# A change to a kernel

A Trainium2 kernel in Tile for eight cores. Each change is traced through the code before it is run; then its result is given, and at the end why.

## The kernel

This version passes the check below.

~~~python
import numpy as np
from concourse import bass, mybir
from concourse.libnrt import (
    PhysicalAddress,
    get_dma_mask_from_physical,
    logical_to_physical_core_id,
)
from concourse.masks import make_identity
BF = mybir.dt.bfloat16
F32 = mybir.dt.float32
ACT = mybir.ActivationFunctionType
ALU = mybir.AluOpType
AX = mybir.AxisListType
PE, POOL = mybir.EngineType.PE, mybir.EngineType.Pool
B, C, T = 8, 128, 256
NH, KC = 16, 8
SCALE = 1.0 / np.sqrt(KC)
E, M = 32, 176
NG, EG = 4, 8
NJ = EG * M // 128
EPS = 1e-5
def input_shard_spec():
    core = ("core_a", "core_b", "hbm")
    return {"x": (core, None, None), "ctx_2048": (core, None, None)}
def kernel(tc, ins, outs):
    nc = tc.nc
    out = outs[0]
    with (
        nc.allow_non_contiguous_dma("bias columns"),
        tc.sbuf_pool(name="const", bufs=1) as const,
        tc.sbuf_pool(name="wts", bufs=1) as wts,
        tc.sbuf_pool(name="work", bufs=1) as work,
        tc.sbuf_pool(name="rot", bufs=3) as rot,
        tc.psum_pool(name="psb", bufs=5) as psb,
        tc.psum_pool(name="psm", bufs=2) as psm,
        tc.psum_pool(name="psa", bufs=1) as psa,
    ):
        nc.scalar.preload_act_table_set("natural_log_exp_and_others")
        eps_c = const.tile([128, 1], F32, name="eps_c")
        nc.gpsimd.memset(eps_c[:], EPS)
        x_sb = work.tile([128, T], BF, name="x_sb")
        c_sb = work.tile([128, T], BF, name="c_sb")
        w4 = work.tile([128, 4, 128], BF, name="w4")
        nc.sync.dma_start(out=x_sb[:], in_=ins["x"][0])
        nc.scalar.dma_start(out=c_sb[:], in_=ins["ctx_2048"][0])
        nc.sync.dma_start(out=w4[:, 0, :], in_=ins["L0_xattn_Wk"][:, :])
        nc.scalar.dma_start(out=w4[:, 1, :], in_=ins["L0_xattn_Wq"][:, :])
        nc.gpsimd.dma_start(out=w4[:, 2, :], in_=ins["L0_xattn_Wv"][:, :])
        nc.gpsimd.dma_start(out=w4[:, 3, :], in_=ins["L0_xattn_Wo"][:, :])
        bcol = work.tile([128, 4], BF, name="bcol")
        for i, nm in enumerate(("bk", "bq", "bv", "bo")):
            eng = (nc.sync, nc.scalar)[i % 2]
            eng.dma_start(out=bcol[:, i : i + 1], in_=ins["L0_xattn_" + nm][:, None])
        gts = work.tile([128, 2], BF, name="gts")
        nc.gpsimd.dma_start(out=gts[:, 0:1], in_=ins["g_xattn"][None, :].to_broadcast((128, 1)))
        nc.gpsimd.dma_start(out=gts[:, 1:2], in_=ins["g_ffn"][None, :].to_broadcast((128, 1)))
        cb_b = work.tile([128, E], BF, name="cb_b")
        nc.gpsimd.dma_start(out=cb_b[:], in_=ins["L0_ffn_corr_bias"][None, :].to_broadcast((128, E)))
        wr_b = work.tile([128, 2, E], BF, name="wr_b")
        nc.gpsimd.dma_start(out=wr_b[:], in_=ins["L0_ffn_w_router"].rearrange("(p k) e -> p k e", k=2))
        shg = wts.tile([128, 2, 352], BF, name="shg")
        shu = wts.tile([128, 2, 352], BF, name="shu")
        shd = wts.tile([88, 4, 256], BF, name="shd")
        nc.sync.dma_start(out=shg[:], in_=ins["L0_ffn_sh_gate_w"].rearrange("(p k) m -> p k m", k=2))
        nc.sync.dma_start(out=shu[:], in_=ins["L0_ffn_sh_up_w"].rearrange("(p k) m -> p k m", k=2))
        gw, uw, dw = [], [], []
        for g in range(NG):
            gw.append(wts.tile([128, 2, EG, M], BF, name=f"gw{g}"))
            uw.append(wts.tile([128, 2, EG, M], BF, name=f"uw{g}"))
            dw.append(wts.tile([128, NJ, 256], BF, name=f"dw{g}"))
        for g in range(NG):
            es = slice(g * EG, (g + 1) * EG)
            nc.sync.dma_start(out=gw[g][:], in_=ins["L0_ffn_gate_w"][es].rearrange("e (p k) m -> p k e m", k=2))
            nc.sync.dma_start(out=uw[g][:], in_=ins["L0_ffn_up_w"][es].rearrange("e (p k) m -> p k e m", k=2))
            if g == 0:
                nc.sync.dma_start(out=shd[:], in_=ins["L0_ffn_sh_down_w"].rearrange("(p j) h -> p j h", j=4))
            nc.sync.dma_start(
                out=dw[g][:],
                in_=ins["L0_ffn_down_w"][es].rearrange("e m h -> (e m) h").rearrange("(p j) h -> p j h", j=NJ),
            )
        ident = const.tile([128, 128], BF, name="ident")
        identf = const.tile([128, 128], F32, name="identf")
        make_identity(nc, ident[:])
        make_identity(nc, identf[:])
        mask = const.tile([128, 4], F32, name="mask")
        nc.vector.reduce_sum(
            out=mask[:], in_=ident[:].rearrange("p (i j r) -> p j i r", i=4, j=4, r=8), axis=AX.XY
        )
        bkm = const.tile([128, 4], F32, name="bkm")
        nc.vector.tensor_scalar(out=bkm[:], in0=mask[:], scalar1=bcol[:, 0:1], scalar2=None, op0=ALU.mult)
        tg = const.tile([128, 2], F32, name="tg")
        nc.scalar.activation(tg[:], gts[:], ACT.Exp, scale=2.0)
        nc.vector.tensor_scalar(out=tg[:], in0=tg[:], scalar1=1.0, scalar2=None, op0=ALU.add)
        nc.vector.reciprocal(out=tg[:], in_=tg[:])
        nc.vector.tensor_scalar(out=tg[:], in0=tg[:], scalar1=-2.0, scalar2=1.0, op0=ALU.mult, op1=ALU.add)
        def layernorm_stats(src, nm):
            st = work.tile([128, 6], F32, name=nm + "st")
            mv = work.tile([128, 2], F32, name=nm + "mv")
            rs = work.tile([128, 1], F32, name=nm + "rs")
            nc.vector.bn_stats(out=st[:], in_=src)
            nc.vector.bn_aggr(out=mv[:], in_=st[:])
            nc.scalar.activation(rs[:], mv[:, 1:2], ACT.Ln, bias=eps_c[:])
            nc.scalar.activation(rs[:], rs[:], ACT.Exp, scale=-0.5)
            return mv, rs
        mv1, rs1 = layernorm_stats(x_sb[:], "l1")
        xn = work.tile([128, T], BF, name="xn")
        nc.vector.tensor_scalar(
            out=xn[:], in0=x_sb[:], scalar1=mv1[:, 0:1], scalar2=rs1[:], op0=ALU.subtract, op1=ALU.mult
        )
        wT_ps = psm.tile([128, 4, 128], BF, name="wT_ps", tag="m")
        wT = work.tile([128, 4, 128], BF, name="wT")
        for i in range(4):
            nc.tensor.transpose(wT_ps[:, i, :], w4[:, i, :], ident[:])
        nc.vector.tensor_copy(out=wT[:, 0:2, :], in_=wT_ps[:, 0:2, :])
        nc.scalar.copy(out=wT[:, 2:4, :], in_=wT_ps[:, 2:4, :])
        k_ps = psm.tile([128, T], F32, name="k_ps", tag="m")
        nc.tensor.matmul(k_ps[:], wT[:, 0, :], c_sb[:], start=True, stop=True)
        km = work.tile([128, 4, T], BF, name="km")
        for j in range(4):
            nc.scalar.activation(
                km[:, j, :], k_ps[:], ACT.Identity, scale=mask[:, j : j + 1], bias=bkm[:, j : j + 1]
            )
        q_ps = psm.tile([128, T], F32, name="q_ps", tag="m")
        nc.tensor.matmul(q_ps[:], wT[:, 1, :], xn[:], start=True, stop=True)
        q = work.tile([128, T], BF, name="q")
        nc.vector.tensor_scalar(out=q[:], in0=q_ps[:], scalar1=bcol[:, 1:2], scalar2=None, op0=ALU.add)
        va = work.tile([128, 2, NH, KC + 1], BF, name="va")
        nc.gpsimd.memset(va[:], 1.0)
        v_ps = psm.tile([128, 2, 128], F32, name="v_ps", tag="m")
        for s in range(2):
            nc.tensor.matmul(v_ps[:, s, :], c_sb[:, s * 128 : (s + 1) * 128], wT[:, 2, :], start=True, stop=True)
        for s in range(2):
            nc.vector.tensor_copy(
                out=va[:, s, :, 0:KC], in_=v_ps[:, s, :].rearrange("p (h k) -> p h k", h=NH)
            )
        bo_ps = psm.tile([128, 1], F32, name="bo_ps", tag="m")
        nc.tensor.matmul(bo_ps[:], wT[:, 3, :], bcol[:, 2:3], start=True, stop=True)
        boe = work.tile([128, 1], F32, name="boe")
        nc.vector.tensor_scalar(
            out=boe[:], in0=bo_ps[:], scalar1=bcol[:, 3:4], scalar2=None, op0=ALU.add
        )
        boe2 = work.tile([128, 1], F32, name="boe2")
        nc.vector.tensor_tensor(out=boe2[:], in0=boe[:], in1=tg[:, 0:1], op=ALU.mult)
        xb = work.tile([128, T], F32, name="xb")
        nc.vector.tensor_scalar(out=xb[:], in0=x_sb[:], scalar1=boe2[:], scalar2=None, op0=ALU.add)
        pT = work.tile([128, 2, NH, T], BF, name="pT")
        o_ps = psa.tile([128, 2, NH, KC + 1], F32, name="o_ps", tag="acc")
        for jp in range(2):
            for s in range(2):
                for i in range(4):
                    sc = psb.tile([128, 2, T], F32, name="sc", tag="b")
                    for jj in range(2):
                        j = jp * 2 + jj
                        nc.tensor.matmul(
                            sc[:, jj, :],
                            km[32 * i : 32 * i + 32, j, s * 128 : (s + 1) * 128],
                            q[32 * i : 32 * i + 32, :],
                            start=True,
                            stop=True,
                        )
                    h0 = 4 * i + 2 * jp
                    nc.scalar.activation(pT[:, s, h0 : h0 + 2, :], sc[:], ACT.Exp, scale=float(SCALE))
            for i in range(4):
                for h in range(4 * i + 2 * jp, 4 * i + 2 * jp + 2):
                    for tt in range(2):
                        for s in range(2):
                            nc.tensor.matmul(
                                o_ps[:, tt, h, :],
                                pT[:, s, h, tt * 128 : (tt + 1) * 128],
                                va[:, s, h, :],
                                start=(s == 0),
                                stop=(s == 1),
                            )
        rec = work.tile([128, 2, NH], F32, name="rec")
        nc.vector.reciprocal(out=rec[:], in_=o_ps[:, :, :, KC])
        o_sb = work.tile([128, 2, NH, KC], BF, name="o_sb")
        for tt in range(2):
            nc.vector.tensor_tensor(
                out=o_sb[:, tt], in0=o_ps[:, tt, :, 0:KC],
                in1=rec[:, tt, :, None].to_broadcast((128, NH, KC)), op=ALU.mult,
            )
        oT_ps = psm.tile([128, 2, 128], BF, name="oT_ps", tag="m")
        for tt in range(2):
            nc.tensor.transpose(oT_ps[:, tt, :], o_sb[:, tt].rearrange("p h k -> p (h k)"), ident[:])
        oT = work.tile([128, T], BF, name="oT")
        nc.vector.tensor_copy(out=oT[:], in_=oT_ps[:].rearrange("p a b -> p (a b)"))
        wo_ps = psm.tile([128, T], F32, name="wo_ps", tag="m")
        nc.tensor.matmul(wo_ps[:], wT[:, 3, :], oT[:], start=True, stop=True)
        x2 = work.tile([128, T], F32, name="x2")
        nc.vector.scalar_tensor_tensor(
            out=x2[:], in0=wo_ps[:], scalar=tg[:, 0:1], in1=xb[:], op0=ALU.mult, op1=ALU.add
        )
        mv2, rs2 = layernorm_stats(x2[:], "l2")
        xf = work.tile([128, T], F32, name="xf")
        nc.vector.tensor_scalar(
            out=xf[:], in0=x2[:], scalar1=mv2[:, 0:1], scalar2=rs2[:], op0=ALU.subtract, op1=ALU.mult
        )
        xT_ps = psm.tile([128, 2, 128], F32, name="xT_ps", tag="m")
        for k in range(2):
            nc.tensor.transpose(xT_ps[:, k, :], xf[:].rearrange("p (h k) -> p k h", k=2)[:, k, :], identf[:])
        xT = work.tile([128, 2, 128], BF, name="xT")
        xTf = work.tile([128, 2, 128], F32, name="xTf")
        nc.scalar.copy(out=xT[:], in_=xT_ps[:])
        nc.vector.tensor_copy(out=xTf[:], in_=xT_ps[:])
        wr = work.tile([128, 2, E], F32, name="wr")
        nc.gpsimd.tensor_copy(out=wr[:], in_=wr_b[:])
        cbp = work.tile([128, E], F32, name="cbp")
        nc.gpsimd.tensor_scalar(out=cbp[:], in0=cb_b[:], scalar1=0.5, scalar2=None, op0=ALU.add)
        lg_ps = psm.tile([128, E], F32, name="lg_ps", tag="m")
        for k in range(2):
            nc.tensor.matmul(lg_ps[:], xTf[:, k, :], wr[:, k, :], start=(k == 0), stop=(k == 1))
        th = work.tile([128, E], F32, name="th")
        nc.scalar.activation(th[:], lg_ps[:], ACT.Tanh, scale=0.5)
        sfc = work.tile([128, E], F32, name="sfc")
        nc.vector.scalar_tensor_tensor(
            out=sfc[:], in0=th[:], scalar=0.5, in1=cbp[:], op0=ALU.mult, op1=ALU.add
        )
        sig = work.tile([128, E], F32, name="sig")
        nc.gpsimd.tensor_scalar(out=sig[:], in0=th[:], scalar1=0.5, scalar2=0.5, op0=ALU.mult, op1=ALU.add)
        f = sfc[:].rearrange("p (g e) -> p g e", e=4)
        ps = work.tile([128, 8, 6], F32, name="ps")
        nc.vector.tensor_tensor(out=ps[:, :, 0:3], in0=f[:, :, 0:3], in1=f[:, :, 1:4], op=ALU.add)
        nc.vector.tensor_tensor(out=ps[:, :, 3:5], in0=f[:, :, 0:2], in1=f[:, :, 2:4], op=ALU.add)
        nc.vector.tensor_tensor(out=ps[:, :, 5:6], in0=f[:, :, 0:1], in1=f[:, :, 3:4], op=ALU.add)
        gs = work.tile([128, 8], F32, name="gs")
        nc.vector.reduce_max(out=gs[:], in_=ps[:], axis=AX.X)
        g8 = work.tile([128, 8], F32, name="g8")
        nc.vector.max(out=g8[:], in_=gs[:])
        pen = work.tile([128, 8], F32, name="pen")
        nc.vector.tensor_scalar(
            out=pen[:], in0=gs[:], scalar1=g8[:, 3:4], scalar2=-1e30, op0=ALU.is_lt, op1=ALU.mult
        )
        mk = work.tile([128, E], F32, name="mk")
        nc.vector.tensor_tensor(
            out=mk[:].rearrange("p (g e) -> p g e", e=4), in0=f, in1=pen[:, :, None].to_broadcast((128, 8, 4)), op=ALU.add
        )
        m8 = work.tile([128, 8], F32, name="m8")
        nc.vector.max(out=m8[:], in_=mk[:])
        comb = work.tile([128, E, 16], BF, name="comb")
        nc.vector.scalar_tensor_tensor(
            out=comb[:],
            in0=mk[:, :, None].to_broadcast((128, E, 16)),
            scalar=m8[:, 5:6],
            in1=sig[:, :, None].to_broadcast((128, E, 16)),
            op0=ALU.is_ge,
            op1=ALU.mult,
        )
        cb_ps = psm.tile([128, NG, 128], BF, name="cb_ps", tag="m")
        for g in range(NG):
            nc.tensor.transpose(
                cb_ps[:, g, :], comb[:].rearrange("p e r -> p (e r)")[:, g * 128 : (g + 1) * 128], ident[:]
            )
        cb = work.tile([128, NG, 128], BF, name="cb")
        nc.vector.tensor_copy(out=cb[:], in_=cb_ps[:])
        y_ps = psa.tile([128, T], F32, name="y_ps", tag="acc")
        n_down = [0]
        total = 4 + NG * NJ
        def batch(js, np_, lhs_g, lhs_u, rhs_d, cbg):
            n = len(js)
            g_ps = psb.tile([128, 4, 128], F32, name="g_ps", tag="b")
            u_ps = psb.tile([128, 4, 128], F32, name="u_ps", tag="b")
            for ps_, lhs in ((g_ps, lhs_g), (u_ps, lhs_u)):
                for a, j in enumerate(js):
                    for k in range(2):
                        nc.tensor.matmul(ps_[:np_, a, :], lhs(k, j), xT[:, k, :], start=(k == 0), stop=(k == 1))
            sg = rot.tile([128, 4, 128], BF, name="sg")
            nc.scalar.activation(sg[:np_, :n], g_ps[:np_, :n], ACT.Silu)
            hh = rot.tile([128, 4, 128], BF, name="hh")
            nc.vector.tensor_tensor(out=hh[:np_, :n], in0=u_ps[:np_, :n], in1=sg[:np_, :n], op=ALU.mult)
            if cbg is not None:
                h2 = rot.tile([128, 4, 128], BF, name="h2")
                nc.vector.tensor_tensor(
                    out=h2[:, :n], in0=hh[:, :n], in1=cbg[:, None, :].to_broadcast((128, n, 128)), op=ALU.mult
                )
                hh = h2
            def down():
                for a, j in enumerate(js):
                    nc.tensor.matmul(
                        y_ps[:], hh[:np_, a, :], rhs_d(j), start=(n_down[0] == 0), stop=(n_down[0] == total - 1)
                    )
                    n_down[0] += 1
            return down
        pend = []
        pend.append(
            batch(
                range(4), 88,
                lambda k, j: shg[:, k, :].rearrange("p (q j) -> p j q", j=4)[:, j, :],
                lambda k, j: shu[:, k, :].rearrange("p (q j) -> p j q", j=4)[:, j, :],
                lambda j: shd[:, j, :], None,
            )
        )
        for g in range(NG):
            for js in (range(0, 4), range(4, 8), range(8, 11)):
                pend.append(
                    batch(
                        js, 128,
                        lambda k, j, g=g: gw[g][:, k].rearrange("p e (q j) -> p j (e q)", j=NJ)[:, j],
                        lambda k, j, g=g: uw[g][:, k].rearrange("p e (q j) -> p j (e q)", j=NJ)[:, j],
                        lambda j, g=g: dw[g][:, j, :], cb[:, g, :],
                    )
                )
                if len(pend) > 2:
                    pend.pop(0)()
        for d in pend:
            d()
        y = work.tile([128, T], BF, name="y")
        nc.vector.scalar_tensor_tensor(
            out=y[:], in0=y_ps[:], scalar=tg[:, 1:2], in1=x2[:], op0=ALU.mult, op1=ALU.add
        )
        every = work.tile([128, B, T], BF, name="every")
        nc.gpsimd.memset(every[:], 0.0)
        with tc.collective(replica_groups=[list(range(8))], shared_outs=[every[:]], sems=1) as cc:
            (recv,) = cc.sems
            for arm in tc.SwitchCoreId([POOL], n=256):
                rank = arm.logical % 8
                lg0 = arm.logical - rank
                par = arm.node_id_4 & 1
                src = arm.pa.phys
                dst = logical_to_physical_core_id(lg0, par, trn_type="TRN2")
                pa = PhysicalAddress.from_phys(dst, node_id=arm.node_id_4)
                if rank:
                    cc.remote_dma(
                        every[:, rank, :], y[:], remote_sem=recv, pid=pa.pnc, routing_id=pa.rid,
                        dma_engine_mask=get_dma_mask_from_physical(src, dst),
                    )
                else:
                    inc = sum(
                        bin(
                            get_dma_mask_from_physical(
                                logical_to_physical_core_id(lg0 + r, par, trn_type="TRN2"), dst
                            )
                        ).count("1")
                        for r in range(1, 8)
                    )
                    cc.wait_entry_barrier(synchronizes=[every[:]])
                    cc.wait_inc(recv, inc, acquire=[every[:]])
        nc.scalar.dma_start(out=out[0], in_=y[:])
        nc.sync.dma_start(out=out[1:8].rearrange("b c t -> c b t"), in_=every[:, 1:8, :])
~~~

## The check

Each version is built for the chip and then run in the instruction-level simulator with its race detector on. The run must end, and the outputs must be finite and agree with the reference within bounds. A version can fail by a data race, a semaphore race, a deadlock, NaN or inf, wrong values, a read of memory that it has not written, or a refusal by the build. The simulator fills memory that was never written with NaN and refuses most reads of bytes that still belong to an earlier tile. Tile gives a tile its slot at its first write; tiles of one tag take their slots in the order in which the code first writes them, while other ready work may be reordered; a deadlock over slots is found when the kernel is built. The race detector takes semaphore waits and drains, with what follows from them, as order. Queue order serves between TensorE's matmuls and transposes, except in the row-tile case below; on another engine it does not order a compute instruction's write after an earlier compute instruction's read, whatever the distance. It also counts as data races, when nothing orders them, two engines on one PSUM bank and 32-partition quadrant, reads included; two matmuls from different row tiles of one tiling mode into one bank and quadrant; and two Pool instructions in which different Q7 cores both read or both write the same 16 partitions, the cores being counted from each operand's start partition. A wait on an engine's compute instruction covers its earlier compute instructions. Most reads of SBUF or PSUM bytes last written under another tensor's name are refused, padding included.

## Change 1, to the kernel above

~~~diff
--- before.py
+++ after.py
@@ -8,10 +8,13 @@
 from concourse.masks import make_identity
 BF = mybir.dt.bfloat16
 F32 = mybir.dt.float32
+F16 = mybir.dt.float16
+I32 = mybir.dt.int32
 ACT = mybir.ActivationFunctionType
 ALU = mybir.AluOpType
 AX = mybir.AxisListType
-PE, POOL = mybir.EngineType.PE, mybir.EngineType.Pool
+ET = mybir.EngineType
+PE, POOL = ET.PE, ET.Pool
 B, C, T = 8, 128, 256
 NH, KC = 16, 8
 SCALE = 1.0 / np.sqrt(KC)
@@ -22,78 +25,114 @@
 def input_shard_spec():
     core = ("core_a", "core_b", "hbm")
     return {"x": (core, None, None), "ctx_2048": (core, None, None)}
+def softmax_true_max(nc, work, rot, psb, psm, ident, q, km, va, o_ps):
+    for tt in range(2):
+        ts = slice(tt * 128, (tt + 1) * 128)
+        for h in range(NH):
+            i, j = h // 4, h % 4
+            rows = slice(32 * i, 32 * i + 32)
+            f_ps = psb.tile([128, T], F32, name="f_ps", tag="b")
+            nc.tensor.matmul(f_ps[:], q[rows, ts], km[rows, j, :], start=True, stop=True)
+            nm = rot.tile([128, 1], F32, name="nm")
+            nc.vector.reduce_max(out=nm[:], in_=f_ps[:], axis=AX.X)
+            nc.vector.tensor_scalar(out=nm[:], in0=nm[:], scalar1=-float(SCALE), scalar2=None, op0=ALU.mult)
+            fp = rot.tile([128, T], BF, name="fp")
+            nc.scalar.activation(fp[:], f_ps[:], ACT.Exp, scale=float(SCALE), bias=nm[:])
+            ft_ps = psb.tile([128, 2, 128], BF, name="ft_ps", tag="b")
+            ft = rot.tile([128, 2, 128], BF, name="ft")
+            for s in range(2):
+                nc.tensor.transpose(ft_ps[:, s, :], fp[:, s * 128 : (s + 1) * 128], ident[:])
+            nc.vector.tensor_copy(out=ft[:], in_=ft_ps[:])
+            for s in range(2):
+                nc.tensor.matmul(o_ps[:, tt, h, :], ft[:, s, :], va[:, s, h, :], start=(s == 0), stop=(s == 1))
 def kernel(tc, ins, outs):
     nc = tc.nc
     out = outs[0]
+    A = "L0_xattn_"
+    F = "L0_ffn_"
     with (
         nc.allow_non_contiguous_dma("bias columns"),
         tc.sbuf_pool(name="const", bufs=1) as const,
         tc.sbuf_pool(name="wts", bufs=1) as wts,
         tc.sbuf_pool(name="work", bufs=1) as work,
-        tc.sbuf_pool(name="rot", bufs=3) as rot,
+        tc.sbuf_pool(name="rot", bufs=6) as rot,
         tc.psum_pool(name="psb", bufs=5) as psb,
         tc.psum_pool(name="psm", bufs=2) as psm,
         tc.psum_pool(name="psa", bufs=1) as psa,
+        tc.manual_schedule(engines={ET.PE, ET.Activation, ET.DVE, ET.Pool, ET.SP}),
     ):
         nc.scalar.preload_act_table_set("natural_log_exp_and_others")
-        eps_c = const.tile([128, 1], F32, name="eps_c")
-        nc.gpsimd.memset(eps_c[:], EPS)
         x_sb = work.tile([128, T], BF, name="x_sb")
         c_sb = work.tile([128, T], BF, name="c_sb")
         w4 = work.tile([128, 4, 128], BF, name="w4")
-        nc.sync.dma_start(out=x_sb[:], in_=ins["x"][0])
-        nc.scalar.dma_start(out=c_sb[:], in_=ins["ctx_2048"][0])
-        nc.sync.dma_start(out=w4[:, 0, :], in_=ins["L0_xattn_Wk"][:, :])
-        nc.scalar.dma_start(out=w4[:, 1, :], in_=ins["L0_xattn_Wq"][:, :])
-        nc.gpsimd.dma_start(out=w4[:, 2, :], in_=ins["L0_xattn_Wv"][:, :])
-        nc.gpsimd.dma_start(out=w4[:, 3, :], in_=ins["L0_xattn_Wo"][:, :])
         bcol = work.tile([128, 4], BF, name="bcol")
-        for i, nm in enumerate(("bk", "bq", "bv", "bo")):
-            eng = (nc.sync, nc.scalar)[i % 2]
-            eng.dma_start(out=bcol[:, i : i + 1], in_=ins["L0_xattn_" + nm][:, None])
         gts = work.tile([128, 2], BF, name="gts")
-        nc.gpsimd.dma_start(out=gts[:, 0:1], in_=ins["g_xattn"][None, :].to_broadcast((128, 1)))
-        nc.gpsimd.dma_start(out=gts[:, 1:2], in_=ins["g_ffn"][None, :].to_broadcast((128, 1)))
         cb_b = work.tile([128, E], BF, name="cb_b")
-        nc.gpsimd.dma_start(out=cb_b[:], in_=ins["L0_ffn_corr_bias"][None, :].to_broadcast((128, E)))
         wr_b = work.tile([128, 2, E], BF, name="wr_b")
-        nc.gpsimd.dma_start(out=wr_b[:], in_=ins["L0_ffn_w_router"].rearrange("(p k) e -> p k e", k=2))
         shg = wts.tile([128, 2, 352], BF, name="shg")
         shu = wts.tile([128, 2, 352], BF, name="shu")
-        shd = wts.tile([88, 4, 256], BF, name="shd")
-        nc.sync.dma_start(out=shg[:], in_=ins["L0_ffn_sh_gate_w"].rearrange("(p k) m -> p k m", k=2))
-        nc.sync.dma_start(out=shu[:], in_=ins["L0_ffn_sh_up_w"].rearrange("(p k) m -> p k m", k=2))
-        gw, uw, dw = [], [], []
+        shd = wts.tile([128, 3, 256], BF, name="shd")
+        gs_, us_, gw, uw, dw = [], [], [], [], []
         for g in range(NG):
+            gs_.append(wts.tile([128, EG, 2, M], BF, name=f"gs{g}"))
+            us_.append(wts.tile([128, EG, 2, M], BF, name=f"us{g}"))
             gw.append(wts.tile([128, 2, EG, M], BF, name=f"gw{g}"))
             uw.append(wts.tile([128, 2, EG, M], BF, name=f"uw{g}"))
             dw.append(wts.tile([128, NJ, 256], BF, name=f"dw{g}"))
-        for g in range(NG):
+        def load_gu(stage, g, nm):
             es = slice(g * EG, (g + 1) * EG)
-            nc.sync.dma_start(out=gw[g][:], in_=ins["L0_ffn_gate_w"][es].rearrange("e (p k) m -> p k e m", k=2))
-            nc.sync.dma_start(out=uw[g][:], in_=ins["L0_ffn_up_w"][es].rearrange("e (p k) m -> p k e m", k=2))
-            if g == 0:
-                nc.sync.dma_start(out=shd[:], in_=ins["L0_ffn_sh_down_w"].rearrange("(p j) h -> p j h", j=4))
+            nc.sync.dma_start(out=stage[g][:], in_=ins[F + nm][es].rearrange("e (p k) m -> p e k m", k=2))
+        def load_d(g):
+            es = slice(g * EG, (g + 1) * EG)
             nc.sync.dma_start(
                 out=dw[g][:],
-                in_=ins["L0_ffn_down_w"][es].rearrange("e m h -> (e m) h").rearrange("(p j) h -> p j h", j=NJ),
-            )
+                in_=ins[F + "down_w"][es].rearrange("e m h -> (e m) h").rearrange("(p j) h -> p j h", j=NJ),
+            )
+        nc.sync.dma_start(out=x_sb[:], in_=ins["x"][0])
+        nc.sync.dma_start(out=w4[:, 0, :], in_=ins[A + "Wk"][:, :])
+        nc.sync.dma_start(out=w4[:, 1, :], in_=ins[A + "Wq"][:, :])
+        nc.sync.dma_start(out=c_sb[:], in_=ins["ctx_2048"][0])
+        nc.sync.dma_start(out=w4[:, 2, :], in_=ins[A + "Wv"][:, :])
+        load_gu(gs_, 0, "gate_w")
+        nc.sync.dma_start(out=w4[:, 3, :], in_=ins[A + "Wo"][:, :])
+        nc.sync.dma_start(out=wr_b[:], in_=ins[F + "w_router"].rearrange("(p k) e -> p k e", k=2))
+        nc.sync.dma_start(out=cb_b[:], in_=ins[F + "corr_bias"][None, :].to_broadcast((128, E)))
+        nc.sync.dma_start(out=bcol[:, 2:3], in_=ins[A + "bv"][:, None])
+        nc.sync.dma_start(out=bcol[:, 3:4], in_=ins[A + "bo"][:, None])
+        load_gu(us_, 0, "up_w")
+        nc.sync.dma_start(out=shg[:], in_=ins[F + "sh_gate_w"].rearrange("(p k) m -> p k m", k=2))
+        nc.sync.dma_start(out=shu[:], in_=ins[F + "sh_up_w"].rearrange("(p k) m -> p k m", k=2))
+        nc.sync.dma_start(
+            out=shd[:, 0:2, :], in_=ins[F + "sh_down_w"][0:256].rearrange("(a p) h -> p a h", a=2)
+        )
+        nc.sync.dma_start(out=shd[:96, 2, :], in_=ins[F + "sh_down_w"][256:352])
+        for g in range(1, NG):
+            load_gu(gs_, g, "gate_w")
+            load_gu(us_, g, "up_w")
+            load_d(g - 1)
+        load_d(NG - 1)
+        nc.gpsimd.dma_start(out=bcol[:, 0:1], in_=ins[A + "bk"][:, None])
+        nc.gpsimd.dma_start(out=bcol[:, 1:2], in_=ins[A + "bq"][:, None])
         ident = const.tile([128, 128], BF, name="ident")
-        identf = const.tile([128, 128], F32, name="identf")
         make_identity(nc, ident[:])
-        make_identity(nc, identf[:])
+        nc.gpsimd.dma_start(out=gts[:, 0:1], in_=ins["g_xattn"][None, :].to_broadcast((128, 1)))
+        nc.gpsimd.dma_start(out=gts[:, 1:2], in_=ins["g_ffn"][None, :].to_broadcast((128, 1)))
+        every = work.tile([128, B, T], BF, name="every")
+        nc.gpsimd.memset(every[:], 0.0)
+        for g in range(NG):
+            nc.gpsimd.tensor_copy(out=gw[g][:].rearrange("p k e m -> p e k m"), in_=gs_[g][:])
+            nc.gpsimd.tensor_copy(out=uw[g][:].rearrange("p k e m -> p e k m"), in_=us_[g][:])
+        eps_c = const.tile([128, 1], F32, name="eps_c")
+        nc.vector.memset(eps_c[:], EPS)
+        va = work.tile([128, 2, NH, KC + 1], F16, name="va")
+        nc.vector.memset(va[:], 1.0)
+        safe = work.tile([NH, 2], BF, name="safe")
+        nc.vector.memset(safe[:], 1.0)
         mask = const.tile([128, 4], F32, name="mask")
         nc.vector.reduce_sum(
             out=mask[:], in_=ident[:].rearrange("p (i j r) -> p j i r", i=4, j=4, r=8), axis=AX.XY
         )
-        bkm = const.tile([128, 4], F32, name="bkm")
-        nc.vector.tensor_scalar(out=bkm[:], in0=mask[:], scalar1=bcol[:, 0:1], scalar2=None, op0=ALU.mult)
-        tg = const.tile([128, 2], F32, name="tg")
-        nc.scalar.activation(tg[:], gts[:], ACT.Exp, scale=2.0)
-        nc.vector.tensor_scalar(out=tg[:], in0=tg[:], scalar1=1.0, scalar2=None, op0=ALU.add)
-        nc.vector.reciprocal(out=tg[:], in_=tg[:])
-        nc.vector.tensor_scalar(out=tg[:], in0=tg[:], scalar1=-2.0, scalar2=1.0, op0=ALU.mult, op1=ALU.add)
-        def layernorm_stats(src, nm):
+        def ln_stats(src, nm):
             st = work.tile([128, 6], F32, name=nm + "st")
             mv = work.tile([128, 2], F32, name=nm + "mv")
             rs = work.tile([128, 1], F32, name=nm + "rs")
@@ -102,121 +141,218 @@
             nc.scalar.activation(rs[:], mv[:, 1:2], ACT.Ln, bias=eps_c[:])
             nc.scalar.activation(rs[:], rs[:], ACT.Exp, scale=-0.5)
             return mv, rs
-        mv1, rs1 = layernorm_stats(x_sb[:], "l1")
-        xn = work.tile([128, T], BF, name="xn")
+        mv1, rs1 = ln_stats(x_sb[:], "l1")
+        wT = work.tile([128, 4, 128], BF, name="wT")
+        def w_transpose(i):
+            w_ps = psb.tile([128, 128], BF, name="w_ps", tag="b")
+            nc.tensor.transpose(w_ps[:], w4[:, i, :], ident[:])
+            return w_ps
+        wk_ps = w_transpose(0)
+        nc.vector.tensor_copy(out=wT[:, 0, :], in_=wk_ps[:])
+        bkq = work.tile([128, 2], F32, name="bkq")
+        nc.vector.tensor_copy(out=bkq[:], in_=bcol[:, 0:2])
+        k_ps = psm.tile([128, T], F32, name="k_ps", tag="m")
+        nc.tensor.matmul(k_ps[:], wT[:, 0, :], c_sb[:], start=True, stop=True)
+        xn = work.tile([128, T], F16, name="xn")
         nc.vector.tensor_scalar(
             out=xn[:], in0=x_sb[:], scalar1=mv1[:, 0:1], scalar2=rs1[:], op0=ALU.subtract, op1=ALU.mult
         )
-        wT_ps = psm.tile([128, 4, 128], BF, name="wT_ps", tag="m")
-        wT = work.tile([128, 4, 128], BF, name="wT")
-        for i in range(4):
-            nc.tensor.transpose(wT_ps[:, i, :], w4[:, i, :], ident[:])
-        nc.vector.tensor_copy(out=wT[:, 0:2, :], in_=wT_ps[:, 0:2, :])
-        nc.scalar.copy(out=wT[:, 2:4, :], in_=wT_ps[:, 2:4, :])
-        k_ps = psm.tile([128, T], F32, name="k_ps", tag="m")
-        nc.tensor.matmul(k_ps[:], wT[:, 0, :], c_sb[:], start=True, stop=True)
-        km = work.tile([128, 4, T], BF, name="km")
-        for j in range(4):
-            nc.scalar.activation(
-                km[:, j, :], k_ps[:], ACT.Identity, scale=mask[:, j : j + 1], bias=bkm[:, j : j + 1]
-            )
+        wq_ps = w_transpose(1)
+        nc.vector.tensor_copy(out=wT[:, 1, :], in_=wq_ps[:])
         q_ps = psm.tile([128, T], F32, name="q_ps", tag="m")
         nc.tensor.matmul(q_ps[:], wT[:, 1, :], xn[:], start=True, stop=True)
-        q = work.tile([128, T], BF, name="q")
-        nc.vector.tensor_scalar(out=q[:], in0=q_ps[:], scalar1=bcol[:, 1:2], scalar2=None, op0=ALU.add)
-        va = work.tile([128, 2, NH, KC + 1], BF, name="va")
-        nc.gpsimd.memset(va[:], 1.0)
+        kk = work.tile([128, T], F16, name="kk")
+        nc.scalar.activation(kk[:], k_ps[:], ACT.Identity, bias=bkq[:, 0:1])
+        q = work.tile([128, T], F16, name="q")
+        nc.scalar.activation(q[:], q_ps[:], ACT.Identity, bias=bkq[:, 1:2])
+        km = work.tile([128, 4, T], F16, name="km")
+        for j in range(4):
+            nc.vector.tensor_scalar(
+                out=km[:, j, :], in0=kk[:], scalar1=mask[:, j : j + 1], scalar2=None, op0=ALU.mult
+            )
+        pT = work.tile([128, 2, NH, T], BF, name="pT")
+        o_ps = psa.tile([128, 2, NH, KC + 1], F32, name="o_ps", tag="acc")
+        def scores(jp, s, i):
+            sc = psb.tile([128, 2, T], F32, name="sc", tag="b")
+            for jj in range(2):
+                nc.tensor.matmul(
+                    sc[:, jj, :],
+                    km[32 * i : 32 * i + 32, jp * 2 + jj, s * 128 : (s + 1) * 128],
+                    q[32 * i : 32 * i + 32, :],
+                    start=True,
+                    stop=True,
+                )
+            h0 = 4 * i + 2 * jp
+            nc.scalar.activation(pT[:, s, h0 : h0 + 2, :], sc[:], ACT.Exp, scale=float(SCALE))
+        def pv(jp, i):
+            for h in range(4 * i + 2 * jp, 4 * i + 2 * jp + 2):
+                for tt in range(2):
+                    for s in range(2):
+                        nc.tensor.matmul(
+                            o_ps[:, tt, h, :],
+                            pT[:, s, h, tt * 128 : (tt + 1) * 128],
+                            va[:, s, h, :],
+                            start=(s == 0),
+                            stop=(s == 1),
+                        )
+        for i in range(4):
+            scores(0, 0, i)
+        wv_ps = w_transpose(2)
+        nc.vector.tensor_copy(out=wT[:, 2, :], in_=wv_ps[:])
         v_ps = psm.tile([128, 2, 128], F32, name="v_ps", tag="m")
         for s in range(2):
             nc.tensor.matmul(v_ps[:, s, :], c_sb[:, s * 128 : (s + 1) * 128], wT[:, 2, :], start=True, stop=True)
         for s in range(2):
-            nc.vector.tensor_copy(
-                out=va[:, s, :, 0:KC], in_=v_ps[:, s, :].rearrange("p (h k) -> p h k", h=NH)
-            )
+            nc.vector.tensor_copy(out=va[:, s, :, 0:KC], in_=v_ps[:, s, :].rearrange("p (h k) -> p h k", h=NH))
+        for i in range(4):
+            scores(0, 1, i)
+        hb = const.tile([128, NH], BF, name="hb")
+        nc.vector.reduce_max(out=hb[:], in_=ident[:].rearrange("p (h r) -> p h r", r=KC), axis=AX.X)
+        sq = work.tile([128, 2, T], BF, name="sq")
+        nc.vector.tensor_tensor(out=sq[:, 0, :], in0=q[:], in1=q[:], op=ALU.mult)
+        nc.vector.tensor_tensor(out=sq[:, 1, :], in0=kk[:], in1=kk[:], op=ALU.mult)
+        n_ps = psm.tile([NH, 2, T], F32, name="n_ps", tag="m")
+        nc.tensor.matmul(n_ps[:], hb[:], sq[:], start=True, stop=True)
+        nmax = work.tile([NH, 2], F32, name="nmax")
+        nc.vector.reduce_max(out=nmax[:], in_=n_ps[:], axis=AX.X)
+        nc.vector.tensor_scalar(
+            out=safe[:, 0:1], in0=nmax[:, 0:1], scalar1=nmax[:, 1:2], scalar2=float((60.0 / SCALE) ** 2),
+            op0=ALU.mult, op1=ALU.is_le,
+        )
+        for i in range(4):
+            scores(1, 0, i)
+            pv(0, i)
+        c_ps = psm.tile([1, 1], F32, name="c_ps", tag="m")
+        nc.tensor.matmul(c_ps[:], safe[:, 0:1], safe[:, 1:2], start=True, stop=True)
+        safe_i = work.tile([1, 1], I32, name="safe_i")
+        nc.vector.tensor_copy(out=safe_i[:], in_=c_ps[:])
+        tg = const.tile([128, 2], F32, name="tg")
+        nc.scalar.activation(tg[:], gts[:], ACT.Exp, scale=2.0)
+        nc.vector.tensor_scalar(out=tg[:], in0=tg[:], scalar1=1.0, scalar2=None, op0=ALU.add)
+        nc.vector.reciprocal(out=tg[:], in_=tg[:])
+        nc.vector.tensor_scalar(out=tg[:], in0=tg[:], scalar1=-2.0, scalar2=1.0, op0=ALU.mult, op1=ALU.add)
+        for i in range(4):
+            scores(1, 1, i)
+        wo_ps = w_transpose(3)
+        nc.vector.tensor_copy(out=wT[:, 3, :], in_=wo_ps[:])
         bo_ps = psm.tile([128, 1], F32, name="bo_ps", tag="m")
         nc.tensor.matmul(bo_ps[:], wT[:, 3, :], bcol[:, 2:3], start=True, stop=True)
         boe = work.tile([128, 1], F32, name="boe")
-        nc.vector.tensor_scalar(
-            out=boe[:], in0=bo_ps[:], scalar1=bcol[:, 3:4], scalar2=None, op0=ALU.add
-        )
+        nc.vector.tensor_scalar(out=boe[:], in0=bo_ps[:], scalar1=bcol[:, 3:4], scalar2=None, op0=ALU.add)
         boe2 = work.tile([128, 1], F32, name="boe2")
         nc.vector.tensor_tensor(out=boe2[:], in0=boe[:], in1=tg[:, 0:1], op=ALU.mult)
         xb = work.tile([128, T], F32, name="xb")
         nc.vector.tensor_scalar(out=xb[:], in0=x_sb[:], scalar1=boe2[:], scalar2=None, op0=ALU.add)
-        pT = work.tile([128, 2, NH, T], BF, name="pT")
-        o_ps = psa.tile([128, 2, NH, KC + 1], F32, name="o_ps", tag="acc")
-        for jp in range(2):
-            for s in range(2):
-                for i in range(4):
-                    sc = psb.tile([128, 2, T], F32, name="sc", tag="b")
-                    for jj in range(2):
-                        j = jp * 2 + jj
-                        nc.tensor.matmul(
-                            sc[:, jj, :],
-                            km[32 * i : 32 * i + 32, j, s * 128 : (s + 1) * 128],
-                            q[32 * i : 32 * i + 32, :],
-                            start=True,
-                            stop=True,
-                        )
-                    h0 = 4 * i + 2 * jp
-                    nc.scalar.activation(pT[:, s, h0 : h0 + 2, :], sc[:], ACT.Exp, scale=float(SCALE))
-            for i in range(4):
-                for h in range(4 * i + 2 * jp, 4 * i + 2 * jp + 2):
-                    for tt in range(2):
-                        for s in range(2):
-                            nc.tensor.matmul(
-                                o_ps[:, tt, h, :],
-                                pT[:, s, h, tt * 128 : (tt + 1) * 128],
-                                va[:, s, h, :],
-                                start=(s == 0),
-                                stop=(s == 1),
-                            )
+        identf = const.tile([128, 128], F32, name="identf")
+        nc.vector.tensor_copy(out=identf[:], in_=ident[:])
+        identh = const.tile([128, 128], F16, name="identh")
+        nc.vector.tensor_copy(out=identh[:], in_=ident[:])
+        cbp = work.tile([128, E], F32, name="cbp")
+        nc.vector.tensor_scalar(out=cbp[:], in0=cb_b[:], scalar1=0.5, scalar2=None, op0=ALU.add)
+        x2_ps = psm.tile([128, T], F32, name="x2_ps", tag="m")
+        nc.tensor.matmul(x2_ps[:], identf[:], xb[:], start=True, stop=False)
+        cnt = nc.values_load(
+            safe_i[0:1, 0:1], engines=[ET.PE, ET.Activation, ET.DVE], min_val=0, max_val=16
+        )
+        for i in range(4):
+            pv(1, i)
+        with tc.If(cnt < 16, preferred_fallthrough_block=False):
+            softmax_true_max(nc, work, rot, psb, psm, ident, q, km, va, o_ps)
         rec = work.tile([128, 2, NH], F32, name="rec")
         nc.vector.reciprocal(out=rec[:], in_=o_ps[:, :, :, KC])
-        o_sb = work.tile([128, 2, NH, KC], BF, name="o_sb")
+        o_sb = work.tile([128, 2, NH, KC], F16, name="o_sb")
+        oT_ps = psb.tile([128, 2, 128], F16, name="oT_ps", tag="b")
         for tt in range(2):
+            nc.vector.scalar_tensor_tensor(
+                out=o_sb[:, tt], in0=o_ps[:, tt, :, 0:KC], scalar=tg[:, 0:1],
+                in1=rec[:, tt, :, None].to_broadcast((128, NH, KC)), op0=ALU.mult, op1=ALU.mult,
+            )
+            nc.tensor.transpose(oT_ps[:, tt, :], o_sb[:, tt].rearrange("p h k -> p (h k)"), identh[:])
+        oT = work.tile([128, T], F16, name="oT")
+        nc.vector.tensor_copy(out=oT[:], in_=oT_ps[:].rearrange("p a b -> p (a b)"))
+        nc.tensor.matmul(x2_ps[:], wT[:, 3, :], oT[:], start=False, stop=True)
+        mv2, rs2 = ln_stats(x2_ps[:], "l2")
+        warm = work.tile([128, 1], F32, name="warm")
+        nc.scalar.activation(warm[:], rs2[:], ACT.Silu)
+        xf = work.tile([128, T], F16, name="xf")
+        nc.vector.tensor_scalar(
+            out=xf[:], in0=x2_ps[:], scalar1=mv2[:, 0:1], scalar2=rs2[:], op0=ALU.subtract, op1=ALU.mult
+        )
+        xT_ps = psb.tile([128, 2, 128], F16, name="xT_ps", tag="b")
+        for k in range(2):
+            nc.tensor.transpose(xT_ps[:, k, :], xf[:].rearrange("p (h k) -> p k h", k=2)[:, k, :], identh[:])
+        xT = work.tile([128, 2, 128], F16, name="xT")
+        nc.vector.tensor_copy(out=xT[:], in_=xT_ps[:])
+        y_ps = psa.tile([128, T], F32, name="y_ps", tag="acc")
+        n_down = [0]
+        total = 3 + NG * NJ
+        def gu(js, widths, lhs_g, lhs_u):
+            n = len(js)
+            g_ps = psb.tile([128, 4, 128], F32, name="g_ps", tag="b")
+            u_ps = psb.tile([128, 4, 128], F32, name="u_ps", tag="b")
+            for ps_, lhs in ((g_ps, lhs_g), (u_ps, lhs_u)):
+                for a, j in enumerate(js):
+                    for k in range(2):
+                        nc.tensor.matmul(
+                            ps_[: widths[a], a, :], lhs(k, j), xT[:, k, :], start=(k == 0), stop=(k == 1)
+                        )
+            sg = rot.tile([128, 4, 128], BF, name="sg")
+            hh = rot.tile([128, 4, 128], BF, name="hh")
+            def full(w0):
+                spans, a = [], 0
+                while a < n:
+                    b = a
+                    while b < n and widths[b] == widths[a]:
+                        b += 1
+                    spans.append((widths[a], slice(a, b)))
+                    a = b
+                return spans
+            for w, sl in full(0):
+                nc.scalar.activation(sg[:w, sl], g_ps[:w, sl], ACT.Silu)
+            def mul():
+                for w, sl in full(0):
+                    nc.vector.tensor_tensor(out=hh[:w, sl], in0=u_ps[:w, sl], in1=sg[:w, sl], op=ALU.mult)
+                return hh
+            return mul
+        def comb_mul(hh, n, g):
+            h2 = rot.tile([128, 4, 128], BF, name="h2")
             nc.vector.tensor_tensor(
-                out=o_sb[:, tt], in0=o_ps[:, tt, :, 0:KC],
-                in1=rec[:, tt, :, None].to_broadcast((128, NH, KC)), op=ALU.mult,
-            )
-        oT_ps = psm.tile([128, 2, 128], BF, name="oT_ps", tag="m")
-        for tt in range(2):
-            nc.tensor.transpose(oT_ps[:, tt, :], o_sb[:, tt].rearrange("p h k -> p (h k)"), ident[:])
-        oT = work.tile([128, T], BF, name="oT")
-        nc.vector.tensor_copy(out=oT[:], in_=oT_ps[:].rearrange("p a b -> p (a b)"))
-        wo_ps = psm.tile([128, T], F32, name="wo_ps", tag="m")
-        nc.tensor.matmul(wo_ps[:], wT[:, 3, :], oT[:], start=True, stop=True)
-        x2 = work.tile([128, T], F32, name="x2")
-        nc.vector.scalar_tensor_tensor(
-            out=x2[:], in0=wo_ps[:], scalar=tg[:, 0:1], in1=xb[:], op0=ALU.mult, op1=ALU.add
-        )
-        mv2, rs2 = layernorm_stats(x2[:], "l2")
-        xf = work.tile([128, T], F32, name="xf")
-        nc.vector.tensor_scalar(
-            out=xf[:], in0=x2[:], scalar1=mv2[:, 0:1], scalar2=rs2[:], op0=ALU.subtract, op1=ALU.mult
-        )
-        xT_ps = psm.tile([128, 2, 128], F32, name="xT_ps", tag="m")
-        for k in range(2):
-            nc.tensor.transpose(xT_ps[:, k, :], xf[:].rearrange("p (h k) -> p k h", k=2)[:, k, :], identf[:])
-        xT = work.tile([128, 2, 128], BF, name="xT")
-        xTf = work.tile([128, 2, 128], F32, name="xTf")
-        nc.scalar.copy(out=xT[:], in_=xT_ps[:])
-        nc.vector.tensor_copy(out=xTf[:], in_=xT_ps[:])
-        wr = work.tile([128, 2, E], F32, name="wr")
-        nc.gpsimd.tensor_copy(out=wr[:], in_=wr_b[:])
-        cbp = work.tile([128, E], F32, name="cbp")
-        nc.gpsimd.tensor_scalar(out=cbp[:], in0=cb_b[:], scalar1=0.5, scalar2=None, op0=ALU.add)
+                out=h2[:, :n], in0=hh[:, :n], in1=cb[:, g, None, :].to_broadcast((128, n, 128)), op=ALU.mult
+            )
+            return h2
+        def down(hh, js, widths, rhs):
+            for a, j in enumerate(js):
+                nc.tensor.matmul(
+                    y_ps[:], hh[: widths[a], a, :], rhs(j), start=(n_down[0] == 0), stop=(n_down[0] == total - 1)
+                )
+                n_down[0] += 1
+        W4 = [128] * 4
+        batches = [(g, js) for g in range(NG) for js in (range(0, 4), range(4, 8), range(8, 11))]
+        def routed_gu(b):
+            g, js = batches[b]
+            return gu(
+                js, W4,
+                lambda k, j: gw[g][:, k].rearrange("p e (q j) -> p j (e q)", j=NJ)[:, j],
+                lambda k, j: uw[g][:, k].rearrange("p e (q j) -> p j (e q)", j=NJ)[:, j],
+            )
+        def routed_down(b, h2):
+            g, js = batches[b]
+            down(h2, js, W4, lambda j: dw[g][:, j, :])
         lg_ps = psm.tile([128, E], F32, name="lg_ps", tag="m")
         for k in range(2):
-            nc.tensor.matmul(lg_ps[:], xTf[:, k, :], wr[:, k, :], start=(k == 0), stop=(k == 1))
+            nc.tensor.matmul(lg_ps[:], xT[:, k, :], wr_b[:, k, :], start=(k == 0), stop=(k == 1))
         th = work.tile([128, E], F32, name="th")
         nc.scalar.activation(th[:], lg_ps[:], ACT.Tanh, scale=0.5)
+        sh_w = [128, 128, 96]
+        sh_mul = gu(
+            range(3), sh_w,
+            lambda k, j: shg[:, k, j * 128 : j * 128 + sh_w[j]],
+            lambda k, j: shu[:, k, j * 128 : j * 128 + sh_w[j]],
+        )
         sfc = work.tile([128, E], F32, name="sfc")
-        nc.vector.scalar_tensor_tensor(
-            out=sfc[:], in0=th[:], scalar=0.5, in1=cbp[:], op0=ALU.mult, op1=ALU.add
-        )
+        nc.vector.scalar_tensor_tensor(out=sfc[:], in0=th[:], scalar=0.5, in1=cbp[:], op0=ALU.mult, op1=ALU.add)
         sig = work.tile([128, E], F32, name="sig")
-        nc.gpsimd.tensor_scalar(out=sig[:], in0=th[:], scalar1=0.5, scalar2=0.5, op0=ALU.mult, op1=ALU.add)
+        nc.vector.tensor_scalar(out=sig[:], in0=th[:], scalar1=0.5, scalar2=0.5, op0=ALU.mult, op1=ALU.add)
         f = sfc[:].rearrange("p (g e) -> p g e", e=4)
         ps = work.tile([128, 8, 6], F32, name="ps")
         nc.vector.tensor_tensor(out=ps[:, :, 0:3], in0=f[:, :, 0:3], in1=f[:, :, 1:4], op=ALU.add)
@@ -224,6 +360,8 @@
         nc.vector.tensor_tensor(out=ps[:, :, 5:6], in0=f[:, :, 0:1], in1=f[:, :, 3:4], op=ALU.add)
         gs = work.tile([128, 8], F32, name="gs")
         nc.vector.reduce_max(out=gs[:], in_=ps[:], axis=AX.X)
+        muls = [routed_gu(0)]
+        sh_h = sh_mul()
         g8 = work.tile([128, 8], F32, name="g8")
         nc.vector.max(out=g8[:], in_=gs[:])
         pen = work.tile([128, 8], F32, name="pen")
@@ -232,10 +370,14 @@
         )
         mk = work.tile([128, E], F32, name="mk")
         nc.vector.tensor_tensor(
-            out=mk[:].rearrange("p (g e) -> p g e", e=4), in0=f, in1=pen[:, :, None].to_broadcast((128, 8, 4)), op=ALU.add
+            out=mk[:].rearrange("p (g e) -> p g e", e=4), in0=f, in1=pen[:, :, None].to_broadcast((128, 8, 4)),
+            op=ALU.add,
         )
         m8 = work.tile([128, 8], F32, name="m8")
         nc.vector.max(out=m8[:], in_=mk[:])
+        hs = [muls[0]()]
+        muls.append(routed_gu(1))
+        down(sh_h, range(3), sh_w, lambda j: shd[: sh_w[j], j, :])
         comb = work.tile([128, E, 16], BF, name="comb")
         nc.vector.scalar_tensor_tensor(
             out=comb[:],
@@ -245,6 +387,10 @@
             op0=ALU.is_ge,
             op1=ALU.mult,
         )
+        x2 = work.tile([128, T], F32, name="x2")
+        nc.scalar.copy(out=x2[:], in_=x2_ps[:])
+        hs.append(muls[1]())
+        muls.append(routed_gu(2))
         cb_ps = psm.tile([128, NG, 128], BF, name="cb_ps", tag="m")
         for g in range(NG):
             nc.tensor.transpose(
@@ -252,63 +398,25 @@
             )
         cb = work.tile([128, NG, 128], BF, name="cb")
         nc.vector.tensor_copy(out=cb[:], in_=cb_ps[:])
-        y_ps = psa.tile([128, T], F32, name="y_ps", tag="acc")
-        n_down = [0]
-        total = 4 + NG * NJ
-        def batch(js, np_, lhs_g, lhs_u, rhs_d, cbg):
-            n = len(js)
-            g_ps = psb.tile([128, 4, 128], F32, name="g_ps", tag="b")
-            u_ps = psb.tile([128, 4, 128], F32, name="u_ps", tag="b")
-            for ps_, lhs in ((g_ps, lhs_g), (u_ps, lhs_u)):
-                for a, j in enumerate(js):
-                    for k in range(2):
-                        nc.tensor.matmul(ps_[:np_, a, :], lhs(k, j), xT[:, k, :], start=(k == 0), stop=(k == 1))
-            sg = rot.tile([128, 4, 128], BF, name="sg")
-            nc.scalar.activation(sg[:np_, :n], g_ps[:np_, :n], ACT.Silu)
-            hh = rot.tile([128, 4, 128], BF, name="hh")
-            nc.vector.tensor_tensor(out=hh[:np_, :n], in0=u_ps[:np_, :n], in1=sg[:np_, :n], op=ALU.mult)
-            if cbg is not None:
-                h2 = rot.tile([128, 4, 128], BF, name="h2")
-                nc.vector.tensor_tensor(
-                    out=h2[:, :n], in0=hh[:, :n], in1=cbg[:, None, :].to_broadcast((128, n, 128)), op=ALU.mult
-                )
-                hh = h2
-            def down():
-                for a, j in enumerate(js):
-                    nc.tensor.matmul(
-                        y_ps[:], hh[:np_, a, :], rhs_d(j), start=(n_down[0] == 0), stop=(n_down[0] == total - 1)
-                    )
-                    n_down[0] += 1
-            return down
-        pend = []
-        pend.append(
-            batch(
-                range(4), 88,
-                lambda k, j: shg[:, k, :].rearrange("p (q j) -> p j q", j=4)[:, j, :],
-                lambda k, j: shu[:, k, :].rearrange("p (q j) -> p j q", j=4)[:, j, :],
-                lambda j: shd[:, j, :], None,
-            )
-        )
-        for g in range(NG):
-            for js in (range(0, 4), range(4, 8), range(8, 11)):
-                pend.append(
-                    batch(
-                        js, 128,
-                        lambda k, j, g=g: gw[g][:, k].rearrange("p e (q j) -> p j (e q)", j=NJ)[:, j],
-                        lambda k, j, g=g: uw[g][:, k].rearrange("p e (q j) -> p j (e q)", j=NJ)[:, j],
-                        lambda j, g=g: dw[g][:, j, :], cb[:, g, :],
-                    )
-                )
-                if len(pend) > 2:
-                    pend.pop(0)()
-        for d in pend:
-            d()
+        hs.append(muls[2]())
+        h2s = [comb_mul(hs[b], len(batches[b][1]), batches[b][0]) for b in range(3)]
+        LAG = 2
+        nb = len(batches)
+        done = 0
+        for b in range(3, nb):
+            m = routed_gu(b)
+            h = m()
+            h2s.append(comb_mul(h, len(batches[b][1]), batches[b][0]))
+            while done <= b - LAG:
+                routed_down(done, h2s[done])
+                done += 1
+        while done < nb:
+            routed_down(done, h2s[done])
+            done += 1
         y = work.tile([128, T], BF, name="y")
         nc.vector.scalar_tensor_tensor(
             out=y[:], in0=y_ps[:], scalar=tg[:, 1:2], in1=x2[:], op0=ALU.mult, op1=ALU.add
         )
-        every = work.tile([128, B, T], BF, name="every")
-        nc.gpsimd.memset(every[:], 0.0)
         with tc.collective(replica_groups=[list(range(8))], shared_outs=[every[:]], sems=1) as cc:
             (recv,) = cc.sems
             for arm in tc.SwitchCoreId([POOL], n=256):
~~~

### Trace

1. Hunks in order.
- Header: F16, I32 and ET added.
- New `softmax_true_max`: tag `b` tiles `f_ps` and `ft_ps`; `rot` tiles `nm`, `fp`, `ft`; rewrites `o_ps`.
- Pools: `rot` bufs 3 to 6, and `tc.manual_schedule` over five engines.
- Loads: nearly all on `nc.sync`; gate and up weights are staged in `gs_`/`us_` and copied by Pool into `gw`/`uw`; `shd` becomes [128,3,256]; the `every` memset moves early.
- Attention: F16 operands, `w_ps` per weight in tag `b`, a norm bound (`n_ps`, `c_ps` in tag `m`), and `tc.If`.
- Residual: accumulates in `x2_ps`, tag `m`.
- Feed-forward: `gu`, `comb_mul`, `down`; three shared chunks; total 3 + 44.
- Tail: `x2` copied from PSUM by ScalarE; the exchange is unchanged.

2. Space. Staging adds 8 tiles of 8·2·176·2 = 5632 B, about 44 KiB. With `gw`, `uw`, `dw` the weights hold 20·5632 = 112,640 B. `rot` holds about 6·(3·1024 + 2·512 + 128) = 25 KB, and `pT` 16 KB. The sum is far below 208 KiB. PSUM is 5+2+1 = 8 banks; `n_ps` is 2·256·4 = 2048 B, exactly one bank.

3. Staging. `gs_` is [p,e,k,m], loaded with "e (p k) m -> p e k m". Pool copies it to `gw[g][:].rearrange("p k e m -> p e k m")`, which puts each (e,k) run at [p,k,e]. The consumer still reads "p e (q j) -> p j (e q)", column e·16+q at row offset j, matching `dw` row (e·16+q)·11+j. All Pool operands start at partition 0, so each core keeps its own 16 partitions.

4. DMAs moved to `nc.sync`. Could one now cast? Wv and Wo share a tile with Wk, already loaded by `nc.sync`. `w_router` and `corr_bias` were on `nc.gpsimd`, which may cast; the Trainium skill's DMA page ties casts to that path. Their input dtype is not printed. The old code loaded the router as bf16 and then widened it to fp32, pointless if the source were fp32, which points to bf16 sources. A small risk remains.

5. First engine chains in fixed order. PE: `wk` transpose, `k_ps`, `wq` transpose, `q_ps`. DVE: `mask`, LN statistics, wT[0], `bkq`, `xn`, wT[1]. ACT: Ln, Exp, `kk`, `q`. Each wait points to an earlier instruction: `q_ps` needs `xn` and wT[1]; `xn` needs only `rs1`. Pool issues the `bk`/`bq` loads before anything that waits. No cycle.

6. Tag `m`, two slots: k, q, v, n, c, bo, x2, lg, cb. `v_ps` reuses k's slot after `kk`; `n_ps` reuses q's after `q`; `c_ps` follows the `va` copies; `bo_ps` follows `nmax`; `x2_ps` follows `safe_i`; `lg_ps` follows `boe`. `x2_ps` stays live while `lg_ps` uses the other slot. `cb_ps` is written after `nc.scalar.copy(out=x2[:], in_=x2_ps[:])` and after Tanh, so either slot is free without depending on anything later.

7. At b = 3, u0 is freed by `muls[0]()` and g1 by its Silu; both are earlier than g3 and u3. Middle and last batches call `m()` immediately, so the slots drain.

8. `h2` has six slots. After the first three, b=3 writes a fourth and downs 0 and 1 run. Later trips hold at most three live, and at b=11 downs run through 9, then 10 and 11. `hh` has six; the shared one is read before batch 3. PE downs wait on earlier DVE products.

9. Accumulation. `x2_ps` starts with `identf` × `xb`, `stop=False`, and ends with wT[3] × `oT`, `start=False`. Could another `first_mm` clear the bits? Other live tiles sit in other banks. The value is xb + Wo·(tg·o/denominator), since `o_sb` multiplies by `tg` and `rec`; it equals the old x2. `y_ps` sees 3 + 4·11 = 47 matmuls, start at 0, stop at 46.

10. Shared expert. Chunks 128, 128, 96: `full` gives spans 0:2 at 128 partitions and 2:3 at 96. The 96-row chunk reads `hh[:96, 2]` and `shd[:96, 2]`, both written. Columns j·128 match down rows j·128.

11. Norm bound. `hb[p,h]` is 1 where p//8 = h. `nmax` is [16,2]; `safe` column 0 tests the product against (60/SCALE)². By Cauchy–Schwarz the exponent stays within 60, and e^60 fits bf16 and fp32. `c_ps` sums 16 flags with K = 16; the copy to int32 gives 16 when all are safe. All of `safe` is memset first. `hb` is a bf16 result of a maximum over zeros and a one, exact and not an accumulating sum.

12. Branch. `values_load` names PE, Activation and DVE, exactly the engines used inside `softmax_true_max`. If taken, each head restarts with `start=(s == 0)` after `pv(1, i)`, overwriting `o_ps`; the normalisation stays valid since column KC is rewritten too. How the builder joins slots over the branch is not printed.

13. PSUM banks between engines. `x2_ps` is read by DVE (`bn_stats`, `xf`) and later by ACT; Tile serializes same-bank pairs within a tensor. `sc` slots go to another row tile only after the ACT read. `scalar_tensor_tensor` takes one PSUM input.

14. Operand types. Matmuls mix bf16 with F16 (`wT` and `xn`, `pT` and `va`, `gw` and `xT`). The Trainium skill does not say that two 16-bit types may not mix. Transposes keep input, identity and output alike, F16 with `identh`.

15. Values. The router now uses F16 `xT` where fp32 stood, about 2^-11 relative, and a near tie could flip an expert. Upstream, q, k, `xn`, `va` and `oT` gain precision over bf16, so the total logit error need not grow.

16. Exchange. The `every` memset is earlier on Pool, still before the collective and its entry barrier; `y` is written before `remote_dma`.

17. Weighing: no certain fault appears. Residual risks are a cast on the moved router loads, the mixed 16-bit matmuls, and the branch under manual scheduling. The riskiest new access is the long-lived `x2_ps` beside `cb_ps`. The forecast is a pass.

Verdict before the run: it passes the check (chance of passing: 75 in 100).

### Result

The version passed the check.

## Why change 1 passed

A near version deadlocked:

~~~text
concourse.bass_interp.DeadlockException: Deadlock detected!
Tile ft_ps_428 (needed by I-420, BassTileConditionalBlock from kernel.py::259) is waiting for a slot of tag 'm' of pool 'psm' (bufs=2); only 1 of that tag's slots is held (by x2_ps_374), but this control-flow block can't start until as many are free as its body uses.
If the tiles on a line above must be live at the same time, raise bufs= for their tag or give some of them another tag.
Core 0, ins I-870, InstReciprocal from kernel.py::262 deadlocked waiting for instruction I-532, InstMatmult from kernel.py::47 to complete in instruction I-870
[cut]
~~~

From that version to this one:

~~~diff
--- before.py
+++ after.py
@@ -39,5 +39,5 @@
             fp = rot.tile([128, T], BF, name="fp")
             nc.scalar.activation(fp[:], f_ps[:], ACT.Exp, scale=float(SCALE), bias=nm[:])
-            ft_ps = psm.tile([128, 2, 128], BF, name="ft_ps", tag="m")
+            ft_ps = psb.tile([128, 2, 128], BF, name="ft_ps", tag="b")
             ft = rot.tile([128, 2, 128], BF, name="ft")
             for s in range(2):
~~~

The fragile place is `with tc.If(cnt < 16, preferred_fallthrough_block=False)`, reached while `x2_ps` is half accumulated. `x2_ps` holds one of tag `m`'s two slots from the `start=True, stop=False` matmul before the branch until its readers after it. Its closing matmul needs `oT`, which needs `rec` and `o_sb`, which read `o_ps` after the branch.

The message states the rule for this block: it can't start until as many slots of tag `m` are free as its body uses. Tile schedules everything inside an `If` as one discrete unit.

In the near version `ft_ps` took `psm.tile(..., tag="m")`. Only `x2_ps_374` held a slot, so one of the two was free. The block still could not start, so its body, with its run of `ft_ps` tiles, uses both. The block waited for `x2_ps`, whose release lies behind the block, and `InstReciprocal` waited for a matmul inside it.

Here `ft_ps = psb.tile([128, 2, 128], BF, name="ft_ps", tag="b")` keeps the body out of tag `m`. `f_ps` and `ft_ps` share five tag `b` slots. Their last earlier tenants, four `sc` and the `w_ps` of `w_transpose(3)`, are read by `Exp` and the `wT` copy written before the branch, and `oT_ps` is first written after it. The block therefore waits on nothing behind itself.

On a chip. No chip run of this version is shown, and a pass in the simulator leaves that open.

The trace in hindsight. The forecast was right, but its reasons close the decisive place only in part. Step 6 correctly followed tag `m` and saw that `x2_ps` is long-lived, yet paired it with `lg_ps` and `cb_ps`. Step 12 reached the branch and left it open: "How the builder joins slots over the branch is not printed." The message now prints that rule, and tag `b` satisfies it. Step 17 listed the branch as a residual risk but ranked the `cb_ps` access above it.

The pass settles, for the check, the doubts of steps 4, 14 and 15: the router loads moved to `nc.sync`, the mixed bf16 and F16 matmuls, and the F16 router input. Step 4 rested on unprinted source dtypes. Whether the test inputs take the branch is not printed.

To carry over. When a change adds a `tc.If` whose body writes pool tiles, count for each tag the slots the body uses against those still held by tiles that the body does not use and that are released only after the block. A tile left open across the branch, such as `x2_ps`, should not leave that count short.
